# A change to a kernel

A Trainium2 kernel in raw Bass. Each change is traced through the code before it is run; then its result is given, and at the end why.

## The inputs

From the reference program:

~~~python
kernel_name = 'mk_cond_seq_d2_seqx_r8_58cd03'
~~~

The reference program's inputs, by name, type and shape:

~~~text
x: float32 [2, 512, 128]
cond_1024: float32 [2, 128]
L0_cond_ln1_g: float32 [128]
L0_cond_ln1_b: float32 [128]
L0_cond_ln2_g: float32 [128]
L0_cond_ln2_b: float32 [128]
L0_cond_ada_w: float32 [128, 768]
L0_cond_ada_b: float32 [768]
L0_cond_grid_wq: float32 [128, 128]
L0_cond_grid_wk: float32 [128, 128]
L0_cond_grid_wv: float32 [128, 128]
L0_cond_grid_wo: float32 [128, 128]
L0_cond_reg_wq: float32 [128, 128]
L0_cond_reg_wk: float32 [128, 128]
L0_cond_reg_wv: float32 [128, 128]
L0_cond_reg_wo: float32 [128, 128]
L0_cond_ent_wq: float32 [128, 128]
L0_cond_ent_wk: float32 [128, 128]
L0_cond_ent_wv: float32 [128, 128]
L0_cond_ent_wo: float32 [128, 128]
L0_cond_sem_wq: float32 [128, 128]
L0_cond_sem_wk: float32 [128, 128]
L0_cond_sem_wv: float32 [128, 128]
L0_cond_sem_wo: float32 [128, 128]
L0_cond_fus_wg: float32 [512, 4]
L0_cond_fus_bg: float32 [4]
L0_cond_fus_wo: float32 [128, 128]
L0_cond_ffn_w1: float32 [128, 512]
L0_cond_ffn_w2: float32 [512, 128]
L0_cond_ffn_w3: float32 [128, 512]
L1_cond_norm_g: float32 [128]
L1_cond_norm_b: float32 [128]
L1_cond_Wq: float32 [128, 128]
L1_cond_bq: float32 [128]
L1_cond_Wk: float32 [128, 128]
L1_cond_bk: float32 [128]
L1_cond_Wv: float32 [128, 128]
L1_cond_bv: float32 [128]
L1_cond_emb_W: float32 [128, 256]
L1_cond_emb_b: float32 [256]
L1_cond_sn_g: float32 [128]
L1_cond_sn_b: float32 [128]
L1_cond_out_W: float32 [128, 128]
L1_cond_out_b: float32 [128]
~~~

## The kernel

This version passes the check below. Parts that the changes do not touch are left out, as marked.

~~~python
from contextlib import ExitStack
import concourse.bass as bass
from concourse import mybir
F32 = mybir.dt.float32
BF16 = mybir.dt.bfloat16
ALU = mybir.AluOpType
ACT = mybir.ActivationFunctionType
AX = mybir.AxisListType
P = 128
B, S, D = 2, 512, 128
T = B * S
NT = T // P
QT = S // P
H, DH = 16, 8
G = 4
NG = H // G
F = 512
FT = F // P
SCALE = 1.0 / DH ** 0.5
TERMS = 6
DATA = TERMS * DH
HALF = P // 2
# ... lines 23 to 25 left out
CROWS = HALF - DATA
OUTS = 16 * 2 * 3
LOADS = 16 * 2 * 2
STEPS = 2 * B * NG
VW = 32
WARM = 15
WARM_S = 20
T_AT = (5, 7, 9, 11)
O_AT = (10, 11)
# ... lines 35 to 42 stand in the diff
W_WO, W_FWO, W_FWG, W_W1, W_W3, W_W2, W_QV, W_K, W_OUT, W_END = (
    0, 512, 640, 656, 1168, 1680, 2192, 2448, 2576, 2704)
def program(nc, x, pk_a, pk_b, pk_c, rows, cst_bf, stk_c, out):
    ctx = ExitStack()
    with ctx:
        def sb(name, shape, dt=F32):
            return ctx.enter_context(nc.sbuf_tensor(name, shape, dt))
        def sem(name):
            return ctx.enter_context(nc.semaphore(name))
        qk_dram = [[nc.dram_tensor(f"qk_{t}{s}", [B * NG, G, DH, TERMS, S], BF16).ap() for s in "kq"] for t in "gs"]
        x_sb = sb("x_sb", [P, NT, D])
        pa = sb("pa", [P, A_END])
        wb = sb("wb", [P, 1536])
# ... lines 56 to 58 left out
        stk = sb("stk", [P, 4, 2, G // 2, S], BF16)
        nxb = sb("nx", [P, B, S])
        nxs = sb("nxs", [P, B, S])
        vc = sb("vc", [P, 2, B * NG, QT, G * DH])
        vb = sb("vb", [P, 4, QT, G, VW])
        prod = sb("prod", [P, 5 * NT * D])
        parts_mem = sb("parts", [P, 4, 3, B, S], BF16)
        kv = sb("kv", [P, 5, 2, NT, D])
        ql = sb("ql", [P, 2, NT, D])
        o_sb = sb("o_sb", [P, 2, QT, B * NG + 1, G * DH])
        oev = sb("oev", [P, S])
        mneg = sb("mneg", [P, 2, G * QT])
        mres = sb("mres", [P, 2, G * QT])
        mprt = sb("mprt", [P, 2, QT, G, PARTS], BF16)
        mrow = sb("mrow", [G * 3, 2, S], BF16)
        orec = sb("orec", [P, QT * G])
        mv = sb("mv", [P, 4, NT, 2])
        bst = sb("bst", [P, NT, 6])
        rstd = sb("rstd", [P, 4, NT])
        mhalf = sb("mhalf", [P, NT])
        sil = sb("sil", [P, 4, B])
        silb = sb("silb", [P, B, P])
        ada = sb("ada", [P, 6, B])
        ga = sb("ga", [P, 3, B])
        ba = sb("ba", [P, 3, B])
        gr = sb("gr", [P, B, 2 * D])
        ls = sb("ls", [P, 5 * NT * H])
        lsm = sb("lsm", [P, 2, NT * H])
        wop = sb("wop", [P, B, 4, D + 4])
        a_buf = parts_mem[:, :, :, :, :].rearrange("p a b c d -> p (a b c d)")[:, 0:8192].bitcast(F32) \
            .rearrange("p (n g s) -> p n g s", n=2, g=G)
        kvf = kv[:, :, :, :, :].rearrange("p a b c d -> p (a b c d)")
        resid = [kvf[:, S * k:S * (k + 1)] for k in range(3)]
        xh1 = kvf[:, 2048:3072].rearrange("p (t d) -> p t d", t=NT)
        pv = prod[:, :].rearrange("p (n t d) -> p n t d", n=5, t=NT)
        o_loc = pv[:, 1:4:2]
        woT_sb = oev[:, :].rearrange("p (i c) -> p i c", i=4)
        ident = pa[:, A_ID:A_ID + P]
        hmask = pa[:, A_HM:A_HM + P]
        lmask = pa[:, A_LM:A_LM + 3 * NT]
        ident_b = cb[:, 0:P]
        def ident_h(half, f):
            return cb[HALF * half:HALF * (half + 1), P * (2 + f):P * (3 + f)]
        def diag_h(half, f):
            return cb[HALF * half:HALF * (half + 1), P * (4 + f):P * (5 + f)]
        oT_sb = kvf[:, 0:2048].rearrange("p (n i c) -> p n i c", n=QT, i=4)
        xh = kvf[:, 2048:3072].rearrange("p (t d) -> p t d", t=NT)
        nT = kvf[:, 3072:4096].rearrange("p (b s) -> p b s", b=B)
        th = kvf[:, 4096:5120].rearrange("p (n s) -> p n s", n=2)
        hv = kvf[:, 5120:6144].rearrange("p (n s) -> p n s", n=2)
        q_sb = kvf[:, 6144:7168].rearrange("p (t d) -> p t d", t=NT)
        v_sb = kvf[:, 7168:8192].rearrange("p (t d) -> p t d", t=NT)
        ctx_sb = kvf[:, 8192:8448].rearrange("p (b d) -> p b d", b=B)
        kx = kvf[:, 8448:9472].rearrange("p (b s) -> p b s", b=B)
# ... lines 113 to 121 left out
        gate_3 = small[:, 48:80].rearrange("p (k j c) -> p k j c", k=NT // 2, j=2)
        qmx = small[:, 96:224].rearrange("p (b c) -> p b c", b=B)
        qsm = small[:, 224:352].rearrange("p (b c) -> p b c", b=B)
        ksm = small[:, 352:368].rearrange("p (b c) -> p b c", b=B)
        cgb = small[:, 368:624].rearrange("p (b d) -> p b d", b=B)
        cgh = small[:, 624:880].rearrange("p (b d) -> p b d", b=B)
        OUT_BANKS = ((0, 1, 7), (2, 3, 4), (0, 1, 6), (0, 1, 7))
        OW = D + 4
        LAST = ((0, 1, 7), (2, 3, 4))
# ... lines 131 to 136 stand in the diff
          primed s_ready s_max split_step m_split mt_ready mt_evac st_ready st_free a_free o_evac ot_ready o_norm o_rec
          loc_scores loc_max loc_soft loc_exp loc_sum loc_inv loc_out
          woT woT_sb fold_mm fold_sb oT oT_sb p_mm logits gate_exp x1_step
          var2 rstd2 xh2_ready xT2 nx2 h_mm h_tanh h_v u_ready y_mm x2_done
          var3 rstd3 xh3_ready xT3 nx3 qv_mm k_mm q_max qv_ready q_exp k_max k_exp kt_mm kt_sb ctx_mm ctx_sb qT qT_sb
          yl_mm var4 rstd4 xh4_ready xT4 h4 h4_tanh u4 z_mm o_ready gb_ready""".split()
        sm = {n: sem(n) for n in names}
        load_done = [sem(f"load_done{u}") for u in range(4)]
# ... lines 145 to 156 left out
        def _(sp):
            xs = x.rearrange("b (t p) d -> b p t d", p=P)
            sp.dma_start(x_sb[:, 0:QT, :], xs[0]).then_inc(sm["x0_in"], 16)
            sp.dma_start(pa[:, 0:A_GW], pk_a[:, 0:A_GW]).then_inc(sm["pa_in"], 16)
            sp.dma_start(wb[:, 0:512], pk_b[:, 0:512]).then_inc(sm["wqk_in"], 16)
            sp.dma_start(x_sb[:, QT:NT, :], xs[1]).then_inc(sm["x1_in"], 16)
            sp.dma_start(wb[:, 512:1536], pk_b[:, 512:1536]).then_inc(sm["wb_in"], 16)
# ... lines 164 to 167 left out
            for half in range(2):
                sp.dma_start(stk_r[HALF * half + DATA:HALF * (half + 1), :], stk_c).then_inc(sm["cst_in"], 16)
            def parts_out(i):
                b, n = i // 4, i % 4
                ty, side = n // 2, n % 2
                dst = qk_dram[ty][side].rearrange("(b g) h d j q -> b (g h d) j q", b=B)[b]
                runs = ((5, 1, 0), (3, 2, 0), (0, 3, 0)) if side else ((0, 3, 0), (3, 2, 1), (5, 1, 2))
                for k, (j0, c, first) in enumerate(runs):
                    sp.wait_ge(sm[f"part{k + 1}"], i + 1)
                    src = parts_mem[:, n, first:first + (c if side else 1), b, :]
                    sp.dma_start(dst[:, j0:j0 + c, :], src if side else src.broadcast_to([P, c, S])) \
                        .then_inc(qk_out[ty][b], 16)
            def load(u, bg):
                for side in range(2):
                    src = qk_dram[u % 2][side].rearrange("n (p s) d j q -> n s (d j) p q", s=2)
                    for half in range(2):
                        sp.dma_start(stk[HALF * half:HALF * half + DATA, u, side, :, :], src[bg, half]) \
                            .then_inc(load_done[u], 16)
# ... lines 186 to 192 left out
            def neighbours():
                sp.wait_ge(sm["tok_act"], 3 * NT)
                for slot, to, at, edge, tile_to, tile_at in ((0, 1, 0, 0, 1, 0), (2, 0, 1, P - 1, 0, 1)):
                    far = P - 1 - edge
                    end = (NT - 1) * (edge > 0)
                    for dst, src in ((kv[to:to + BULK, slot], kv[at:at + BULK, 1]),
                                     (kv[to + BULK:to + P - 1, slot], kv[at + BULK:at + P - 1, 1]),
                                     (kv[edge:edge + 1, slot, :, tile_to:tile_to + NT - 1],
                                      kv[far:far + 1, 1, :, tile_at:tile_at + NT - 1]),
                                     (kv[edge:edge + 1, slot, :, end], kv[edge:edge + 1, 1, :, end])):
                        sp.dma_start(dst, src).then_inc(sm["kv_moved"], 16)
# ... lines 204 to 227 left out
            for pair in range(NT // 2):
                sp.wait_ge(sm["o_ready"], pair + 1)
                dst = out.rearrange("b (n t p) d -> p (b n) t d", n=2, p=P)
                sp.dma_start(dst[:, pair], x_sb[:, 2 * pair:2 * pair + 2, :]).then_inc(sm["out_done"], 16)
            sp.wait_ge(sm["out_done"], 16 * (NT // 2))
        @block.gpsimd
        def _(gp):
            link = chainer(gp, sm["gp_chain"])
            link(gp.memset(mhalf[:, :], -0.5))
            def inv_std(k, eps, t0, t1, var, ready):
                gp.wait_ge(*var)
                link(gp.tensor_scalar(rstd[:, k, t0:t1], mv[:, k, t0:t1, 1], eps, None, ALU.add))
                gp.tensor_tensor(rstd[:, k, t0:t1], rstd[:, k, t0:t1], mhalf[:, t0:t1], ALU.pow).then_inc(ready, 1)
            gp.memset(vb[:, :, :, :, :], 1.0).then_inc(sm["ones_set"], 1)
            inv_std(0, 1e-6, 0, QT, (sm["var1"], 1), sm["rstd1"])
# ... lines 243 to 252 stand in the diff
            l5 = ls[:, :].rearrange("p (n c) -> p n c", n=5)
            def spread_v(n):
                u, bg = n % 4, n // 2
                gp.tensor_copy(vb[:, u, :, :, 0:DH].rearrange("p k h c -> p k h c"),
                               vc[:, u % 2, bg].rearrange("p k (h c) -> p k h c", h=G)).then_inc(v_done[u], 1)
            def split(step):
                par = step % 2
                m = mneg[:, par, :].rearrange("p (q h) -> p q h", h=G)
                r = mres[:, par, :].rearrange("p (q h) -> p q h", h=G)
                gp.wait_ge(sm["s_max"], 16 * (step + 1))
# ... lines 263 to 266 left out
                gp.tensor_tensor(r, m, mprt[:, par, :, :, 0], ALU.subtract).then_inc(sm["split_step"], 1)
# ... lines 268 to 270 left out
                gp.tensor_tensor(mprt[:, par, :, :, 2], r, mprt[:, par, :, :, 1], ALU.subtract).then_inc(sm["m_split"], 1)
            gp.wait_ge(sm["ones_set"], 1)
            gp.wait_ge(sm["tok_act"], 2 * NT)
# ... lines 274 to 279 left out
            def local_products(n0, n1):
                for n in range(n0, n1):
                    ins = gp.tensor_tensor(pv[:, n], kv[:, n, 0], ql[:, 0 if n < 3 else 1], ALU.mult)
                link(ins)
            def local_halve(n0, n1, w):
                g = slice(n0 * NT * H, n1 * NT * H)
                link(gp.tensor_tensor(pg[:, g, 0:w], pg[:, g, 0:w], pg[:, g, w:2 * w], ALU.add))
            def local_weights(n):
                w = ls[:, n * NT * H:(n + 1) * NT * H].unsqueeze(2).broadcast_to([P, NT * H, DH])
                link(gp.tensor_tensor(pv[:, n].rearrange("p t (h d) -> p (t h) d", d=DH),
# ... lines 290 to 296 stand in the diff
                    local_products(3, 5)
                    local_halve(0, 3, 4)
                elif n == 2:
                    local_halve(3, 5, 4)
                    local_halve(0, 5, 2)
                    link(gp.tensor_tensor(ls[:, :].unsqueeze(2), pg[:, :, 0:1], pg[:, :, 1:2], ALU.add))
                    gp.tensor_tensor(lr, lr, lmask.unsqueeze(2).broadcast_to([P, 3 * NT, H]), ALU.add) \
                        .then_inc(sm["loc_scores"], 1)
                elif n == LOC_SOFT:
                    gp.wait_ge(sm["loc_max"], 1)
                    gp.tensor_tensor(l5[:, 0:3, :], l5[:, 0:3, :], lsm[:, 0:1, :].broadcast_to([P, 3, NT * H]), ALU.subtract)
                    gp.tensor_tensor(l5[:, 3:5, :], l5[:, 3:5, :], lsm[:, 1:2, :].broadcast_to([P, 2, NT * H]),
                                     ALU.subtract).then_inc(sm["loc_soft"], 1)
                elif n == LOC_SOFT + 2:
# ... lines 311 to 314 left out
                elif n == LOC_SOFT + 3:
                    local_weights(1)
                    local_weights(2)
                elif n == LOC_SOFT + 4:
                    local_weights(3)
                    local_weights(4)
                elif n == LOC_SOFT + 5:
# ... lines 322 to 324 left out
                elif n == LOC_SOFT + 6:
                    gp.wait_ge(sm["loc_inv"], 1)
                    for a in range(2):
                        o8 = o_loc[:, a].rearrange("p t (h d) -> p (t h) d", d=DH)
                        ins = gp.tensor_tensor(o8, o8, lsm[:, a, :].unsqueeze(2).broadcast_to([P, NT * H, DH]), ALU.mult)
# ... lines 330 to 338 left out
            gp.tensor_scalar(cgh, cond, 0.5, None, ALU.mult)
            link(gp.tensor_tensor(cgb, cond, rw[:, R_OB:R_OB + P].unsqueeze(1).broadcast_to([P, B, D]), ALU.mult))
            for b in range(B):
                inv_std(1, 1e-6, QT * b, QT * (b + 1), (sm["var2"], b + 1), sm["rstd2"])
            for b in range(B):
# ... lines 344 to 346 left out
                gp.tensor_tensor(xgb[:, t, :], x_sb[:, t, :], cgb[:, b:b + 1, :].broadcast_to([P, QT, D]), ALU.add) \
# ... lines 348 to 350 left out
        def max_evac(act, step, par):
            act.wait_ge(sm["mt_ready"], step + 1)
            act.activation(mrow[:, par, :], bank(7)[0:3 * G, 0:S // 2].bitcast(BF16), ACT.Copy).then_inc(sm["mt_evac"], 1)
        @block.scalar
        def _(act):
# ... lines 356 to 359 left out
            def nx1(b):
                act.wait_ge(sm["xT1"], b + 1)
                act.activation(nxb[:, b, :], bank(b), ACT.Identity, scale=ga[:, 0, b:b + 1],
                               bias=ba[:, 0, b:b + 1]).then_inc(sm["nx_ready"], 1)
            act.wait_ge(sm["ga_ready"], 1)
            nx1(0)
            act.wait_ge(sm["warmed"], 1)
            for i in range(9):
                if i < 8:
                    b, n = i // 4, i % 4
                    act.wait_ge(sm["qk_mm"], i + 1)
                    act.activation(parts_mem[:, n, 0, b, :], bank(4 + n), ACT.Copy, scale=SCALE if n % 2 else 1.0) \
                        .then_inc(sm["part1"], 1)
                if i >= 1:
                    b, n = (i - 1) // 4, (i - 1) % 4
                    act.wait_ge(sm["resid1"], i)
# ... lines 376 to 403 stand in the diff
                act.wait_ge(sm["ot_ready"], n + 1)
                act.activation(oev[:, :], bank(6), ACT.Copy).then_inc(sm["o_evac"], 1)
            def step(n):
                for kt in range(QT):
                    act.wait_ge(sm["a_free"], 4 * n + kt + 1)
                    for p in range(2):
                        act.wait_ge(sm["st_ready"], 8 * n + 2 * kt + p + 1)
                        act.activation(a_buf[:, kt % 2, 2 * p:2 * p + 2, :], ps[:, 2 + 2 * p:4 + 2 * p, :], ACT.Exp) \
# ... lines 412 to 452 left out
            def k_copy(b):
                act.wait_ge(sm["kt_mm"], b + 1)
                act.activation(kt_sb[:, QT * b:QT * (b + 1), :], bank(LAST[b][2]).rearrange("p (t d) -> p t d", t=QT),
                               ACT.Copy).then_inc(sm["kt_sb"], 1)
            def q_copy(b):
                act.wait_ge(sm["qT"], b + 1)
                act.activation(qT_sb[:, b, :], bank(LAST[b][0]), ACT.Copy).then_inc(sm["qT_sb"], 1)
# ... lines 460 to 465 left out
            def o_copy(t):
                act.wait_ge(sm["oT"], t + 1)
                act.activation(oT_sb[:, t % QT], bank(5 + t % 2 * 2).rearrange("p (i c) -> p i c", i=4), ACT.Copy) \
# ... lines 469 to 499 left out
        def _(dve):
            link = chainer(dve, sm["dve_chain"])
            def normalise(k, t, dst, src):
                return dve.tensor_scalar(dst, src, mv[:, k, t, 0:1], rstd[:, k, t:t + 1], ALU.subtract, ALU.mult)
            dve.memset(parts_mem[:, 0, 0, 0, :], 0.0).then_inc(sm["warm_in"], 1)
            def stats1(b):
                dve.wait_ge(sm[f"x{b}_in"], 16)
                for t in range(QT * b, QT * (b + 1)):
                    ins = dve.bn_stats(bst[:, t, :], x_sb[:, t, :])
                link(ins)
                for t in range(QT * b, QT * (b + 1)):
                    ins = dve.bn_aggr(mv[:, 0, t, :], bst[:, t, :])
                ins.then_inc(sm["var1"], 1)
            stats1(0)
            dve.wait_ge(sm["tanh_c"], 1)
            link(dve.scalar_tensor_tensor(sil[:, 1, :], sil[:, 0, :], 1.0, pa[:, C_COND:C_COND + B], ALU.add, ALU.mult))
            dve.tensor_scalar(sil[:, 2, :], sil[:, 1, :], 0.5, None, ALU.mult).then_inc(sm["siluT"], 1)
            dve.wait_ge(sm["var1"], 1)
            dve.wait_ge(sm["rstd1"], 1)
            for t in range(QT):
                normalise(0, t, xh1[:, t, :], x_sb[:, t, :]).then_inc(sm["xh1_ready"], 1)
            dve.wait_ge(sm["ada_mm"], 1)
            link(dve.tensor_tensor(ada[:, :, :], bank(2)[:, 0:12].rearrange("p (j b) -> p j b", b=B),
                                   pa[:, C_ADA:C_ADA + 6].unsqueeze(2).broadcast_to([P, 6, B]), ALU.add))
            sc = ada[:, 0:3, :]
            dve.scalar_tensor_tensor(ga[:, :, :], sc, 1.0,
                                     pa[:, C_GAIN:C_GAIN + 3].unsqueeze(2).broadcast_to([P, 3, B]), ALU.add, ALU.mult)
            link(dve.scalar_tensor_tensor(ba[:, :, :], sc, 1.0,
# ... lines 528 to 552 stand in the diff
                dve.wait_ge(sm["ot_ready"], n + 2)
                dve.reciprocal(orec[:, :].unsqueeze(2), t7[:, :, DH:DH + 1]).then_inc(sm["o_rec"], 1)
            def o_norm(n, ty, slot):
                t4d = bank(7).rearrange("p (q h c) -> p q h c", q=QT, c=VW)
                dve.wait_ge(sm["o_rec"], n + 1)
                dst = o_sb[:, ty, :, slot, :].rearrange("p q (h d) -> p q h d", d=DH)
                inv = orec[:, :].rearrange("p (q h) -> p q h", q=QT).unsqueeze(3).broadcast_to([P, QT, G, DH])
                dve.tensor_tensor(dst, t4d[:, :, :, 0:DH], inv, ALU.mult).then_inc(sm["o_norm"], 1)
            def fold(k):
                i, n, bk = ((0, 3, 6), (3, 1, 7))[k // 3]
                src = bank(bk)[:, 0:n * (D + 4)].rearrange("p (i c) -> p i c", i=n)
                b = k % 3
                if k == 0:
                    dve.wait_ge(sm["fold_mm"], 1)
                if b < B:
                    dve.tensor_tensor(wop[:, b, i:i + n, 0:D], src[:, :, 0:D],
                                      gr[:, b:b + 1, 0:D].broadcast_to([P, n, D]), ALU.mult)
                else:
                    ins = dve.tensor_copy(wop[:, :, i:i + n, D:D + 4],
                                          src[:, :, D:D + 4].unsqueeze(1).broadcast_to([P, B, n, 4]))
                if k == 5:
                    ins.then_inc(sm["fold_sb"], 1)
                    dve.wait_ge(sm["fold_sb"], 1)
                    dve.memset(bank(6), 1.0).then_inc(sm["primed"], 1)
            def gate_rows():
                dve.wait_ge(sm["gr_mm"], 1)
                dve.wait_ge(sm["rg_in"], 16)
                link(dve.tensor_tensor(gr[:, :, :], bank(6).rearrange("p (b c) -> p b c", b=B),
                                       rw[:, R_G:R_G + 256].unsqueeze(1).broadcast_to([P, B, 256]), ALU.add))
                dve.tensor_scalar(gr[:, :, D:2 * D], gr[:, :, D:2 * D], 0.5, None, ALU.mult).then_inc(sm["gr_ready"], 1)
# ... lines 583 to 592 stand in the diff
                    if ahead:
                        row_max(n + 2, r)
                    if r == 8:
                        o_inv(n)
                    if r == 9:
                        o_norm(n, (n + 1) % 2, (n + 1) // 2)
                    if n == LOC_SOFT and r == 3:
                        dve.wait_ge(sm["loc_scores"], 1)
                        link(dve.tensor_tensor(lsm[:, :, :], l5[:, 0:4:3, :], l5[:, 1:5:3, :], ALU.max))
# ... lines 602 to 610 left out
            def gate_logits(k):
# ... lines 612 to 616 left out
                dve.tensor_reduce(g, first3[:, :, D:OW, :], AX.X, ALU.add)
# ... lines 618 to 620 left out
                link(dve.tensor_reduce(gate_r[:, k, 0], g, AX.X, ALU.max))
                dve.tensor_tensor(g, g, gate_r[:, k, 0].unsqueeze(2).broadcast_to([P, 2, 4]), ALU.subtract) \
                    .then_inc(sm["logits"], 1)
            def x1_pair(k):
                g = gate[:, k]
                dve.wait_ge(sm["gate_exp"], k + 1)
                link(dve.tensor_reduce(gate_r[:, k, 1], g, AX.X, ALU.add))
                link(dve.reciprocal(gate_r[:, k, 1], gate_r[:, k, 1]))
                link(dve.tensor_tensor(g, g, gate_r[:, k, 1].unsqueeze(2).broadcast_to([P, 2, 4]), ALU.mult))
                for m in range(8):
# ... lines 631 to 634 left out
                    src = bank(OUT_BANKS[k][j])[:, OW * i:OW * i + D] if i < 3 else \
                        bank(OUT_BANKS[k][2])[:, OW * j:OW * j + D]
                    dve.scalar_tensor_tensor(x_sb[:, t, :], src, g[:, j, i:i + 1], x_sb[:, t, :], ALU.mult, ALU.add) \
                        .then_inc(sm["x1_step"], 1)
            def norm_stats(k, b, src, ready, done=0):
                for t in range(done, QT):
                    ins = dve.bn_stats(bst[:, QT * b + t, :], src[:, t, :])
                link(ins)
                for t in range(QT):
                    ins = dve.bn_aggr(mv[:, k, QT * b + t, :], bst[:, QT * b + t, :])
                ins.then_inc(ready, 1)
            def xhat(k, b, src, var, inv, ready):
                dve.wait_ge(inv, b + 1)
                dve.wait_ge(var, b + 1)
                for t in range(QT):
                    normalise(k, QT * b + t, xh[:, QT * b + t, :], src[:, t, :]).then_inc(ready, 1)
            def tiles(b):
                return x_sb[:, QT * b:QT * (b + 1), :]
# ... lines 653 to 656 left out
            def stats2(b):
                dve.wait_ge(sm["x1_step"], 16 * (b + 1))
                norm_stats(1, b, tiles(b), sm["var2"], done=2)
# ... lines 660 to 664 left out
            def ffn(b, f):
                n = FT * b + f
                dve.wait_ge(sm["h_tanh"], n + 1)
                dve.scalar_tensor_tensor(hv[:, n % 2], th[:, n % 2], 1.0, bank(2 + 2 * (n % 2)), ALU.add, ALU.mult) \
# ... lines 669 to 671 left out
                dve.tensor_tensor(u_sb[:, f, b, :], hv[:, n % 2], bank(3 + 2 * (n % 2)), ALU.mult).then_inc(sm["u_ready"], 1)
            def x2(b):
                dve.wait_ge(sm["y_mm"], b + 1)
                hb = xh[:, QT * b:QT * (b + 1), :]
                link(dve.tensor_tensor(hb, bank(6).rearrange("p (t d) -> p t d", t=QT),
                                       gr[:, b:b + 1, D:2 * D].broadcast_to([P, QT, D]), ALU.mult))
# ... lines 678 to 682 left out
            def k_max(b):
                k = ksm[:, b, :]
                dve.wait_ge(sm["k_mm"], b + 1)
                link(dve.tensor_reduce(k[:, 0:1], bank(LAST[b][2]), AX.X, ALU.max))
                link(dve.tensor_tensor(k[:, 1:2], k[:, 0:1], pa[:, C_BK:C_BK + 1], ALU.add))
                dve.tensor_tensor(k[:, 2:3], pa[:, C_BK:C_BK + 1], k[:, 1:2], ALU.subtract).then_inc(sm["k_max"], 1)
            def heads(b):
                return q_sb[:, QT * b:QT * (b + 1), :].rearrange("p t (h d) -> p (t h) d", d=DH)
            def q_max(b):
# ... lines 692 to 696 left out
                link(dve.tensor_reduce(qmx[:, b, :], heads(b), AX.X, ALU.max))
                dve.tensor_tensor(heads(b), heads(b), qmx[:, b, :].unsqueeze(2).broadcast_to([P, QT * H, DH]), ALU.subtract) \
# ... lines 699 to 702 left out
            def q_sums(b):
                dve.wait_ge(sm["q_exp"], b + 1)
                link(dve.tensor_reduce(qsm[:, b, :], heads(b), AX.X, ALU.add))
                link(dve.reciprocal(qsm[:, b, :], qsm[:, b, :]))
            def context(b):
# ... lines 708 to 710 left out
                dve.scalar_tensor_tensor(ctx_sb[:, b, :], bank(LAST[b][1])[:, 0:D], ksm[:, b, 4:5], hmask,
                                         ALU.mult, ALU.mult).then_inc(sm["ctx_sb"], 1)
            def stats4(b):
                dve.wait_ge(sm["yl_mm"], b + 1)
                yb = xh[:, QT * b:QT * (b + 1), :]
                link(dve.tensor_tensor(yb.rearrange("p t (h d) -> p (t h) d", d=DH),
                                       bank(LAST[b][2]).rearrange("p (g d) -> p g d", d=DH),
                                       qsm[:, b, :].unsqueeze(2).broadcast_to([P, QT * H, DH]), ALU.mult))
# ... lines 719 to 721 left out
            def silu4(b):
                dve.wait_ge(sm["h4_tanh"], b + 1)
                dve.scalar_tensor_tensor(t4[:, b, :], t4[:, b, :], 1.0, hT[:, b, :], ALU.add, ALU.mult) \
                    .then_inc(sm["u4"], 1)
            def result(b):
                dve.wait_ge(sm["gb_ready"], b + 1)
                for half in range(2):
                    t = slice(QT * b + 2 * half, QT * b + 2 * half + 2)
                    dve.wait_ge(sm["z_mm"], 2 * b + half + 1)
                    z = bank(LAST[b][1 - half])[:, 0:2 * D].rearrange("p (t d) -> p t d", t=2)
                    ins = dve.tensor_tensor(xh[:, t, :], z, cgh[:, b:b + 1, :].broadcast_to([P, 2, D]), ALU.mult)
                link(ins)
                for half in range(2):
                    t = slice(QT * b + 2 * half, QT * b + 2 * half + 2)
                    dve.tensor_tensor(x_sb[:, t, :], xh[:, t, :], xgb[:, t, :], ALU.add).then_inc(sm["o_ready"], 1)
# ... lines 737 to 781 left out
        def _(pe):
# ... lines 783 to 785 left out
            for _ in range(WARM):
                ins = pe.matmul(bank(0), parts_mem[:, 0, 0, 0, 0:P], parts_mem[:, 0, 0, 0, :], start=True, stop=True)
# ... lines 788 to 794 left out
            def transposes(bk, src, dst, ready, base):
                for t in range(QT):
                    pe.wait_ge(ready, base + t + 1)
                    ins = pe.transpose(bank(bk)[:, P * t:P * (t + 1)], src[:, base + t, :], ident)
                ins.then_inc(dst, 1)
            transposes(0, xh1, sm["xT1"], sm["xh1_ready"], 0)
            def gate_row_product():
                pe.wait_ge(sm["pg_in"], 16)
                pe.wait_ge(sm["silb_ready"], 1)
                pe.wait_ge(sm["resid1"], 7)
                for b in range(B):
                    ins = pe.matmul(bank(6)[:, 256 * b:256 * (b + 1)], silb[:, b, :], pa[:, A_GW:A_GW + 256],
                                    start=True, stop=True)
                ins.then_inc(sm["gr_mm"], 1)
            def qk_product(i):
                b, n = i // 4, i % 4
                pe.wait_ge(sm["nx_ready"], b + 1)
# ... lines 812 to 851 stand in the diff
            def wo_transposes():
                pe.wait_ge(sm["wo_in"], 16)
# ... lines 854 to 860 stand in the diff
                    dst = bank(6 + i // 3)[:, (D + 4) * (i % 3):(D + 4) * (i % 3 + 1)]
                    pe.matmul(dst[:, 0:D], woT_sb[:, i, :], wc[:, W_FWO:W_FWO + D], start=True, stop=True)
                    ins = pe.matmul(dst[:, D:D + 4], woT_sb[:, i, :], wc[:, W_FWG + 4 * i:W_FWG + 4 * (i + 1)],
                                    start=True, stop=True)
                ins.then_inc(sm["fold_mm"], 1)
# ... lines 866 to 874 stand in the diff
                    ins.then_inc(sm["s_ready"], 1)
# ... lines 876 to 882 stand in the diff
            def score_t(step, kt, h):
                u, half, pair = step % 4, h % 2, h // 2
                at = HALF * half
                if half == 1:
                    pe.wait_ge(sm["st_free"], 8 * step + 2 * kt + pair + 1)
                ins = pe.matmul(bank(2 + h), stk[at:at + MROW + PARTS, u, 0, pair, P * kt:P * (kt + 1)],
                                stk[at:at + MROW + PARTS, u, 1, pair, :], start=True, stop=u % 2 == 1)
                if u % 2 == 1 and half == 0:
                    ins.then_inc(sm["st_ready"], 1)
            def score_t_diag(step, kt, h, f):
                half = h % 2
                if step % 2 == 0:
                    ins = pe.matmul(bank(2 + h)[:, P * kt:P * (kt + 1)], ident_h(half, f), diag_h(half, f),
                                    start=False, stop=f == 1)
                    if half == 0 and f == 1:
                        ins.then_inc(sm["st_ready"], 1)
            def weighted(step, kt, half):
                u = step % 4
                if half == 0:
# ... lines 902 to 905 left out
                q = slice(S // 2 * half, S // 2 * (half + 1))
                for h in range(G):
                    ins = pe.matmul(bank(6)[VW * h:VW * (h + 1), q], vb[:, u, kt, h, :],
                                    a_buf[:, kt % 2, h, q], start=kt == 0 and half == 0, stop=kt == QT - 1 and half == 1)
                if half == 1:
# ... lines 911 to 920 left out
            def max_t(step):
                pe.wait_ge(sm["m_split"], step + 1)
                if step >= 2:
                    pe.wait_ge(sm["o_norm"], step - 1)
                elif step == 1:
                    pe.wait_ge(sm["mt_evac"], 1)
                for q in range(QT):
                    ins = pe.transpose(bank(7)[0:PARTS * G, HALF * q:HALF * (q + 1)].bitcast(BF16),
                                       mprt[:, step % 2, q].rearrange("p h c -> p (h c)"), ident_b)
                ins.then_inc(sm["mt_ready"], 1)
            pe.wait_ge(sm["cb_in"], 16)
# ... lines 932 to 952 stand in the diff
                score_t(0, 0, h)
                for f in range(2):
                    score_t_diag(0, 0, h, f)
            def out_t(t):
                b, q = t // QT, t % QT
                if t == 0:
                    pe.wait_ge(sm["loc_out"], 1)
                    pe.wait_ge(sm["s_max"], 16 * STEPS)
                elif t == QT:
                    pe.wait_ge(sm["o_norm"], STEPS + 1)
                elif t not in (1, QT + 1):
# ... lines 964 to 968 left out
                for i, src in enumerate(srcs):
                    ins = pe.transpose(bank((t % 2, 5 + t % 2 * 2)[b])[:, P * i:P * (i + 1)], src, ident)
                ins.then_inc(sm["oT"], 1)
            def out_product(t):
# ... lines 973 to 976 left out
                elif k >= 2:
                    pe.wait_ge(sm["x1_step"], 8 if k == 2 else 24)
                    pe.wait_ge(sm["o_evac"], STEPS + 1)
                for i in range(4):
                    bk, c = (OUT_BANKS[k][j], OW * i) if i < 3 else (OUT_BANKS[k][2], OW * j)
                    ins = pe.matmul(bank(bk)[:, c:c + OW], oT_sb[:, t % QT, i, :], wop[:, t // QT, i, :],
                                    start=True, stop=True)
                ins.then_inc(sm["p_mm"], 1)
            def score_pair(n, kt, j):
# ... lines 986 to 991 left out
                if ahead:
                    score(*s)
                if more:
                    score_t(*t)
                for f in range(2):
                    if ahead:
                        score_diag(*s, f)
# ... lines 999 to 1003 left out
                elif n == STEPS - 1 and r in O_AT:
                    out_product(O_AT.index(r))
            def step(n):
                for kt in range(QT):
                    if kt == 0 and n + 2 < STEPS:
                        pe.wait_ge(load_done[(n + 2) % 4], LOADS * ((n + 2) // 4 + 1))
# ... lines 1010 to 1015 left out
                    if kt == 0 and n + 1 < STEPS:
                        max_t(n + 1)
# ... lines 1018 to 1073 left out
            def last_product(b):
                pe.wait_ge(sm["u4"], b + 1)
                for half in range(2):
                    for j in range(2):
                        t = 2 * half + j
                        ins = pe.matmul(bank(LAST[b][1 - half])[:, P * j:P * (j + 1)], t4[:, b, P * t:P * (t + 1)],
# ... lines 1080 to 1148 left out
def _constants():
    import numpy as np
    bf = mybir.dt.np(BF16)
    tok = np.arange(S)
    tile, at = tok // P, tok % P
    kside = np.zeros((BIAS, S), np.float32)
    qside = np.zeros((BIAS, S), np.float32)
# ... lines 1156 to 1163 left out
    stk_c = np.zeros((CROWS, 4, 2, G // 2, S), np.float32)
# ... lines 1165 to 1171 left out
    halves = [np.concatenate([m[HALF * f:HALF * (f + 1)]] * 2, 0) for m in (eye, diag) for f in range(2)]
    cst_bf = np.concatenate([eye, diag] + halves, 1)
# ... lines 1174 to 1181 left out
def kernel(**inputs):
# ... lines 1183 to 1193 left out
    cols = np.stack([l0["ln1_g"], l0["ln2_g"], l1["sn_g"], l0["ln1_b"], l0["ln2_b"], l1["sn_b"], l1["norm_g"], l1["norm_b"],
                     l1["bk"], cond[0], cond[1], block(ab, 1), block(ab, 4), block(eb, 0), block(ab, 0), block(ab, 3),
# ... lines 1196 to 1211 left out
    args.append(nc.dram_tensor("out", (B, S, D), F32, kind="ExternalOutput").ap())
# ... lines 1213 to 1215 left out
~~~

## The check

Each version is built for the chip and then run in the instruction-level simulator with its race detector on. The run must end, and the outputs must be finite and agree with the reference within bounds. A version can fail by a data race, a semaphore race, a deadlock, NaN or inf, wrong values, a read of memory that it has not written, or a refusal by the build. The simulator fills memory that was never written with NaN and refuses most reads of bytes that still belong to an earlier tile.

## Change 1, to the kernel above

~~~diff
--- before.py
+++ after.py
@@ -35,8 +35,8 @@
 BULK = 112
 HEADS = (1, 0, 3, 2)
 LOC_SOFT = 4
-WO_EVAC = 11
-MT_EVAC = 17
+WO_AT, FOLD_AT, MT_AT = 4, 6, 11
+TOKENS = 2 * NT + NT // 2
 C_GAIN, C_BIAS, C_NG, C_NB, C_BK, C_COND, C_ADA, C_END = 0, 3, 6, 7, 8, 9, 11, 17
 A_W, A_ID, A_GW, A_HM, A_LM, A_END = (C_END + n for n in (0, 768, 896, 1152, 1280, 1304))
 R_G, R_BQ, R_BV, R_OB, R_COND, R_FB, R_END = 0, 256, 384, 512, 640, 896, 900
@@ -131,6 +131,12 @@
         ps = ctx.enter_context(nc.psum_tensor("ps", [P, 8, 512], F32))
         def bank(i):
             return ps[:, i, :]
+        def lead_bank(r):
+            return r % 2 + 2 * (r // 2 % 2)
+        def token_bank(j):
+            return 2 + j if j < 4 else 4 + j % 2
+        def token_done(j):
+            return 2 * min(j, NT) + max(j - NT, 0)
         names = """warm_in warmed x0_in x1_in pa_in pg_in wqk_in wb_in wo_in wc_in rg_in rw_in cb_in cst_in grid0_out sem0_out
           grid1_out sem1_out kv_moved out_done dve_chain act_chain gp_chain tanh_c siluT silb_ready ada_mm gr_mm ga_ready gr_ready var1 rstd1 xh1_ready xT1
           nx_ready nxs_ready qk_mm part1 resid1 part2 part3 tok_mm tok_act ones_set
@@ -243,10 +249,13 @@
             gp.wait_ge(sm["siluT"], 1)
             gp.tensor_copy(silb[:, :, :], sil[:, 2, :].unsqueeze(2).broadcast_to([P, B, P])).then_inc(sm["silb_ready"], 1)
             inv_std(0, 1e-6, QT, NT, (sm["var1"], 2), sm["rstd1"])
-            gp.wait_ge(sm["rstd1"], 2)
-            for t in range(QT, NT):
-                gp.tensor_scalar(xh1[:, t, :], x_sb[:, t, :], mv[:, 0, t, 0:1], rstd[:, 0, t:t + 1], ALU.subtract, ALU.mult) \
-                    .then_inc(sm["xh1_ready"], 1)
+            for n in range(4):
+                i = 4 + n
+                gp.wait_ge(sm["part2"], i + 1)
+                gp.wait_ge(sm["resid1"], i + 1)
+                gp.wait_ge(sm["part3"], i)
+                gp.tensor_tensor(parts_mem[:, n, 2, 1, :], resid[n % 3], parts_mem[:, n, 1, 1, :], ALU.subtract) \
+                    .then_inc(sm["part3"], 1)
             gp.wait_ge(sm["nx_ready"], 2)
             for par in range(2):
                 gp.tensor_copy(nxs[:, :, par::2], nxb[:, :, 1 - par::2]).then_inc(sm["nxs_ready"], 1)
@@ -290,7 +299,7 @@
                                       kv[:, n, 1].rearrange("p t (h d) -> p (t h) d", d=DH), w, ALU.mult))
             def local_part(n):
                 if n == 0:
-                    gp.wait_ge(sm["tok_act"], 4 * NT)
+                    gp.wait_ge(sm["tok_act"], token_done(TOKENS))
                     gp.wait_ge(sm["kv_moved"], 16 * 8)
                     local_products(0, 3)
                 elif n == 1:
@@ -376,28 +385,33 @@
                     act.activation(parts_mem[:, n, 1, b, :], resid[(i - 1) % 3], ACT.Copy).then_inc(sm["part2"], 1)
                 if i == 3:
                     nx1(1)
+            def wo_evac():
+                act.wait_ge(sm["woT"], 1)
+                act.activation(woT_sb, bank(7).rearrange("p (i c) -> p i c", i=4), ACT.Copy).then_inc(sm["woT_sb"], 1)
             for t in range(NT):
                 act.wait_ge(sm["tok_mm"], t + 1)
-                bk = bank(2 + t % 4)
+                bk = bank(token_bank(t))
                 act.activation(ql[:, :, t, :], bk[:, 0:256].rearrange("p (a d) -> p a d", a=2), ACT.Copy, scale=SCALE) \
                     .then_inc(sm["tok_act"], 1)
                 act.activation(vc[:, :, NG * (t // QT):NG * (t // QT + 1), t % QT, :],
                                bk[:, 256:512].rearrange("p (a g c) -> p a g c", a=2, g=NG), ACT.Copy) \
                     .then_inc(sm["tok_act"], 1)
+                if t == 3 + WO_AT:
+                    wo_evac()
             act.wait_ge(sm["part3"], 8)
-            for j in range(NT, 3 * NT):
+            for j in range(NT, TOKENS):
                 act.wait_ge(sm["tok_mm"], j + 1)
-                src = bank(2 + j % 4)
+                src = bank(token_bank(j))
                 if j < 2 * NT:
                     dst = kv[:, 1:4:2, :, j - NT, :]
                     act.activation(dst, src.rearrange("p (n a d) -> p n a d", n=2, a=2), ACT.Copy).then_inc(sm["tok_act"], 1)
                 else:
-                    act.activation(kv[:, 4, :, j - 2 * NT, :], src[:, 0:256].rearrange("p (a d) -> p a d", a=2), ACT.Copy) \
+                    t = 2 * (j - 2 * NT)
+                    act.activation(kv[:, 4, :, t:t + 2, :], src.rearrange("p (t a d) -> p a t d", t=2, a=2), ACT.Copy) \
                         .then_inc(sm["tok_act"], 1)
-                if j == WO_EVAC:
-                    act.wait_ge(sm["woT"], 1)
-                    act.activation(woT_sb, bank(7).rearrange("p (i c) -> p i c", i=4), ACT.Copy).then_inc(sm["woT_sb"], 1)
-                if j == MT_EVAC:
+                if j == 3 + WO_AT:
+                    wo_evac()
+                if j == 3 + MT_AT:
                     max_evac(act, 0, 0)
             def o_evac(n):
                 act.wait_ge(sm["a_free"], 4 * n + 2)
@@ -528,25 +542,30 @@
                                           pa[:, C_BIAS:C_BIAS + 3].unsqueeze(2).broadcast_to([P, 3, B]), ALU.add, ALU.mult))
             dve.tensor_tensor(ba[:, :, :], ba[:, :, :], ada[:, 3:6, :], ALU.add).then_inc(sm["ga_ready"], 1)
             stats1(1)
-            for i in range(9):
-                if i < 8:
-                    b, n = i // 4, i % 4
-                    dve.wait_ge(sm["part1"], i + 1)
-                    if i >= 3:
-                        dve.wait_ge(sm["part3"], i - 2)
-                    dve.scalar_tensor_tensor(resid[i % 3], bank(4 + n), SCALE if n % 2 else 1.0, parts_mem[:, n, 0, b, :],
-                                             ALU.mult, ALU.subtract).then_inc(sm["resid1"], 1)
-                if i >= 1:
-                    b, n = (i - 1) // 4, (i - 1) % 4
+            def second_norm():
+                dve.wait_ge(sm["var1"], 2)
+                dve.wait_ge(sm["rstd1"], 2)
+                for t in range(QT, NT):
+                    normalise(0, t, xh1[:, t, :], x_sb[:, t, :]).then_inc(sm["xh1_ready"], 1)
+            for i in range(8):
+                b, n = i // 4, i % 4
+                dve.wait_ge(sm["part1"], i + 1)
+                if i >= 3:
+                    dve.wait_ge(sm["part3"], i - 2)
+                dve.scalar_tensor_tensor(resid[i % 3], bank(4 + n), SCALE if n % 2 else 1.0, parts_mem[:, n, 0, b, :],
+                                         ALU.mult, ALU.subtract).then_inc(sm["resid1"], 1)
+                if 1 <= i <= 4:
                     dve.wait_ge(sm["resid1"], i)
                     dve.wait_ge(sm["part2"], i)
-                    dve.tensor_tensor(parts_mem[:, n, 2, b, :], resid[(i - 1) % 3], parts_mem[:, n, 1, b, :], ALU.subtract) \
-                        .then_inc(sm["part3"], 1)
+                    dve.tensor_tensor(parts_mem[:, i - 1, 2, 0, :], resid[(i - 1) % 3], parts_mem[:, i - 1, 1, 0, :],
+                                      ALU.subtract).then_inc(sm["part3"], 1)
+                if i == 2:
+                    second_norm()
             def row_max(step, r):
                 if r == 0 and step >= 2:
                     dve.wait_ge(sm["m_split"], step - 1)
                 dve.wait_ge(sm["s_ready"], 16 * step + r + 1)
-                dve.tensor_reduce(mneg[:, step % 2, r:r + 1], bank(r % 2), AX.X, ALU.max, negate=True) \
+                dve.tensor_reduce(mneg[:, step % 2, r:r + 1], bank(lead_bank(r) if step < 2 else r % 2), AX.X, ALU.max, negate=True) \
                     .then_inc(sm["s_max"], 1)
             def o_inv(n):
                 t7 = bank(7).rearrange("p (n c) -> p n c", c=VW)
@@ -583,10 +602,11 @@
             for step in range(2):
                 for r in range(4 * G):
                     row_max(step, r)
-                    if step == 0 and r == 1:
+                    k = 16 * step + r - 2 * FOLD_AT - 2
+                    if k == 3 - 2 * FOLD_AT:
                         gate_rows()
-                    if step == 1 and 4 <= r < 10:
-                        fold(r - 4)
+                    if 0 <= k < 6:
+                        fold(k)
             def step_max(n):
                 ahead = n + 2 < STEPS
                 for r in range(4 * G):
@@ -812,40 +832,29 @@
                 if i >= 4:
                     pe.wait_ge(sm["resid1"], i - 3)
                 pe.matmul(bank(4 + n), wb[:, P * n:P * (n + 1)], nxb[:, b, :], start=True, stop=True).then_inc(sm["qk_mm"], 1)
-            def token_product(j, halves=(0, 1)):
-                dst = bank(2 + j % 4)
-                if halves[0] == 0:
-                    if j == 0:
-                        pe.wait_ge(sm["ga_ready"], 1)
-                    elif 2 <= j < 4:
-                        pe.wait_ge(sm["resid1"], 3 + j)
-                    elif j >= 4:
-                        done = j - 3
-                        pe.wait_ge(sm["tok_act"], 2 * min(done, NT) + max(done - NT, 0))
-                b, q = j % NT // QT, j % QT
-                side, c = (nxb, 512 * (1 + j // NT)) if j < 2 * NT else (nxs, 1280)
-                for half in halves:
-                    ins = pe.matmul(dst[:, 256 * half:256 * (half + 1)], side[:, b, P * q:P * (q + 1)],
-                                    wb[:, c + 256 * half:c + 256 * (half + 1)], start=True, stop=True)
-                if halves[-1] == 1 or j >= 2 * NT:
-                    ins.then_inc(sm["tok_mm"], 1)
-            def token_unit(k):
-                if k < 24:
-                    token_product(4 + k // 2, (k % 2,))
-                else:
-                    token_product(k - 8, (0,))
+            def token_product(j):
+                dst = bank(token_bank(j))
+                if j == 0:
+                    pe.wait_ge(sm["ga_ready"], 1)
+                elif 2 <= j < 4:
+                    pe.wait_ge(sm["resid1"], 3 + j)
+                elif j >= 4:
+                    pe.wait_ge(sm["tok_act"], token_done(j - 1))
+                for half in range(2):
+                    t, c = (j % NT, 512 * (1 + j // NT) + 256 * half) if j < 2 * NT else (2 * (j - 2 * NT) + half, 1280)
+                    side = nxb if j < 2 * NT else nxs
+                    ins = pe.matmul(dst[:, 256 * half:256 * (half + 1)], side[:, t // QT, P * (t % QT):P * (t % QT + 1)],
+                                    wb[:, c:c + 256], start=True, stop=True)
+                ins.then_inc(sm["tok_mm"], 1)
             pe.wait_ge(sm["wqk_in"], 16)
             for i in range(4):
                 qk_product(i)
             transposes(1, xh1, sm["xT1"], sm["xh1_ready"], QT)
-            pe.wait_ge(sm["wb_in"], 16)
-            for j in range(2):
-                token_product(j)
             for i in range(4, 8):
                 qk_product(i)
-            for j in range(2, 4):
+            pe.wait_ge(sm["wb_in"], 16)
+            for j in range(3):
                 token_product(j)
-            gate_row_product()
             def keep_warm(bk, n):
                 for _ in range(n):
                     pe.matmul(bank(bk)[:, 0:2 * P], ident_b, cb[:, 0:2 * P], start=True, stop=True)
@@ -854,7 +863,7 @@
                 for i in range(4):
                     ins = pe.transpose(bank(7)[:, P * i:P * (i + 1)], wc[:, W_WO + P * i:W_WO + P * (i + 1)], ident)
                 ins.then_inc(sm["woT"], 1)
-            def fold():
+            def wo_fold():
                 pe.wait_ge(sm["woT_sb"], 1)
                 pe.wait_ge(sm["gr_ready"], 1)
                 for i in range(4):
@@ -866,9 +875,11 @@
             def score(step, r):
                 u, half, q, pair = step % 4, r % 2, r // G, r % G // 2
                 at = HALF * half
-                dst = bank(r % 2)
-                if 16 * step + r >= 2:
+                dst = bank(lead_bank(r) if step < 2 else r % 2)
+                if step >= 2:
                     pe.wait_ge(sm["s_max"], 16 * step + r - 1)
+                elif half == 0 and 16 * step + r >= 4:
+                    pe.wait_ge(sm["s_max"], 16 * step + r - 2)
                 ins = pe.matmul(dst, stk[at:at + MROW, u, 1, pair, P * q:P * (q + 1)], stk[at:at + MROW, u, 0, pair, :],
                                 start=True, stop=u % 2 == 1)
                 if u % 2 == 1:
@@ -876,7 +887,8 @@
             def score_diag(step, r, f):
                 half, q = r % 2, r // G
                 if step % 2 == 0:
-                    ins = pe.matmul(bank(r % 2)[:, P * q:P * (q + 1)], ident_h(half, f), diag_h(half, f),
+                    ins = pe.matmul(bank(lead_bank(r) if step < 2 else r % 2)[:, P * q:P * (q + 1)],
+                                    ident_h(half, f), diag_h(half, f),
                                     start=False, stop=f == 1)
                     if f == 1:
                         ins.then_inc(sm["s_ready"], 1)
@@ -932,21 +944,32 @@
             keep_warm(0, WARM_S)
             pe.wait_ge(sm["cst_in"], 32)
             pe.wait_ge(sm["nxs_ready"], 2)
-            for step in range(2):
-                pe.wait_ge(load_done[step], LOADS)
-                for r in range(4 * G):
-                    score(step, r)
-                    for f in range(2):
-                        score_diag(step, r, f)
-                    token_unit(16 * step + r)
-                    if step == 0 and r == 12:
-                        wo_transposes()
-                    if step == 1 and r == 1:
-                        fold()
-                    if step == 1 and r == 10:
-                        pe.wait_ge(sm["fold_sb"], 1)
-                        max_t(0)
-            pe.wait_ge(sm["tok_act"], 4 * NT)
+            def lead_pair(i):
+                n, r = i // 8, 2 * i % 16
+                if r == 0:
+                    pe.wait_ge(load_done[n], LOADS)
+                if i == 1:
+                    pe.wait_ge(sm["tok_act"], token_done(2))
+                score(n, r)
+                score(n, r + 1)
+                for f in range(2):
+                    score_diag(n, r, f)
+                    score_diag(n, r + 1, f)
+            for i in range(4 * G):
+                lead_pair(i)
+                token_product(3 + i)
+                if i == 0:
+                    gate_row_product()
+                if i == WO_AT:
+                    wo_transposes()
+                if i == FOLD_AT:
+                    wo_fold()
+                if i == MT_AT:
+                    pe.wait_ge(sm["fold_sb"], 1)
+                    max_t(0)
+            token_product(TOKENS - 1)
+            pe.wait_ge(sm["tok_act"], token_done(TOKENS))
+            pe.wait_ge(sm["s_max"], 2 * 4 * G)
             for h in HEADS:
                 if h % 2 == 1:
                     pe.wait_ge(m_done[0][h // 2], 32)
~~~

### Trace

1. Hunks in order.
 - Constants: WO_AT, FOLD_AT, MT_AT = 4, 6, 11; TOKENS = 20; WO_EVAC and MT_EVAC are gone.
 - Helpers: `lead_bank` (banks 0-3), `token_bank` (2-5, then 4/5), `token_done` (`tok_act` counts).
 - GpSimd: the `xh1` tiles 4-7 leave; `parts_mem[:, n, 2, 1, :]` and `part3` 5-8 arrive.
 - `local_part(0)`: waits `token_done(TOKENS)`.
 - ScalarE: new token banks, 20 products, paired `kv[:, 4]` copies, moved `wo_evac` and `max_evac`.
 - DVE: `second_norm`, shorter `part3` loop, `row_max` banks, `gate_rows` and `fold` slots.
 - PE: whole-product `token_product`, order of startup work, `wo_fold`, `score` waits and banks, `lead_pair`.

2. Does the move of the second normalisation close a cycle? DVE at i=2 needs `part1` 3 and `part2` 2. ACT gives both by its own i=2, needing `qk_mm` 3 and `resid1` 2. `second_norm` then waits `var1` 2 (stats1(1) is earlier on DVE) and `rstd1` 2 (GpSimd, which waits on nothing later first). It increments `xh1_ready` to 8. PE transposes into bank 1, `xT1` becomes 2, and ACT's `nx1(1)` at i=3 proceeds. DVE i=4 needs `part1` 5, which needs `nx_ready` 2. No cycle. `mv` and `rstd` are both covered by waits.

3. `part3` now has two writers. DVE makes 1-4 (at i=1..4, tile i-1, batch 0). GpSimd n=0 waits `part2` 5, `resid1` 5 and `part3` 4, then makes 5. The first GpSimd increment is therefore behind all four DVE ones, and n=1..3 wait 5, 6, 7, their own. The increments are totally ordered. Operands are fp32 and bf16 in SBUF, so GpSimd may use them, no PSUM being touched.

4. Are the `resid` slots reused safely? DVE i=7 writes resid[1], last used by i=4. It waits `part3` 5, incremented by the GpSimd read, which itself followed `part2` 5, the ACT read. i=5 waits 3 and i=6 waits 4, both DVE's own, each made after the matching `part2`. GpSimd n=3 reads resid[0] with `(7)%3`=1 expected: the code says `resid[n % 3]`. For n=0, i=4, DVE wrote resid[4 % 3] = resid[1], but GpSimd reads `resid[0]`.

5. Checking that index against every trip. ACT uses `resid[(i - 1) % 3]` where its i-1 is the part index: part 4 → 1, part 5 → 2, part 6 → 0, part 7 → 1. DVE writes `resid[i % 3]` with i the part index: the same. GpSimd has `i = 4 + n` and `resid[n % 3]`: part 4 → 0, part 5 → 1, part 6 → 2, part 7 → 0. All four differ. So step 4's claim that the GpSimd read covers resid[1] is corrected: it reads another slot.

6. What does resid[0] hold at n=0? Part 3 wrote it (3 % 3 = 0); part 6 overwrites it. DVE i=6 waits only `part1` 7 and `part3` 4. GpSimd n=0 waits `part2` 5, `resid1` 5, `part3` 4. Nothing orders the GpSimd read of resid[0] against the DVE write at i=6, whose `resid1` value would be 7. For n=1 the read is resid[1]: DVE i=7 waits `part3` 5, which n=0 gives, while n=1 waits `resid1` 6 and `part3` 5. Again nothing orders read against write 7. For n=2 the read is resid[2], written by part 5 and not rewritten later: stale but ordered. For n=3 the read is resid[0], holding part 6, ordered by `resid1` 8.

7. Effect on values: the third bf16 part of batch 1 becomes a wrong residual minus the second part. The wrong residual is of the size of the first rounding error, about 2^-9 of a q or k value, so scores shift slightly. That could be small or large against the bounds; the race in step 6 does not depend on it. A detector that judges ordering by semaphores reports unordered accesses whatever their timing.

8. Does any hidden ordering close the pair n=0 against DVE i=6? DVE i=6 needs `part1` 7, from ACT i=6. ACT i=6 comes after ACT i=5, the producer of `part2` 5, but that orders only the start of GpSimd's read, not its end. At i=6 the DVE loop prints no other wait than this and `part3` 4. `qk_product(6)` waits `resid1` 3. Open.

9. Token banks: products 0,1,2,3 use banks 2,3,4,5, then 4/5 alternate. Product j≥4 waits `token_done(j - 1)`, i.e. products 0..j-2 evacuated: j=4 waits 6, j=9 waits 16, j=19 waits 26. `lead_pair(1)` waits 4 before banks 2 and 3. Closed.

10. Lead rows: r=4 waits `s_max` 2 (rows 0,1 of banks 0,1); step 1 r=0 waits 14, rows 12,13 being in banks 0,1; step 2 r=0 waits 31. `score_t` into bank 2 waits 32. `row_max` uses the same bank formula. Closed.

11. Slot 4: product 16 places tiles 0 and 1 at columns 0 and 256, each (a d); the copy "p (t a d) -> p a t d" matches. Total `tok_act` is 16+8+4 = 28 = `token_done(20)`. Neighbours wait 24, reached.

12. Side work: `gate_rows` at row 5, after PE's i=0. `wo_transposes` after product 7, ACT evacuates at t=7. `wo_fold` at i=6; DVE folds rows 14-19; `fold_sb` is available by pair 9, before i=11. `max_t(0)` follows product 14 and ACT evacuates at j=14. Product 17 waits 24, from ACT after that. No cycle in the printed lines.

13. Weighing: the wrong slot index in the GpSimd `part3` lines is certain. Its first consequence is a read of resid[0] that nothing orders with DVE's write for part 6, and of resid[1] with the write for part 7. Wrong third parts would follow, but they are second and small. The forecast is a data race on the residual buffers.

Verdict before the run: it fails with a data race (chance of passing: 3 in 100).

### Result

The version failed with a data race.

~~~text
RaceCondition: Single-core race (core 0)
WRITE(kv) without proper synchronization with prior op READ(kv) which is Pool instruction #13, but this WRITE is only synchronized with Pool instructions through #12.
Prior Instruction I-309 :  PL TensorTensor wait:S[part3]>=4 out=[dt.bfloat16@parts_set+2560:[[12288, 128], [1, 512]]] in=[dt.float32@kv_set:[[10240, 128], [1, 512]], dt.bfloat16@parts_set+1536:[[12288, 128], [1, 512]]] op=AluOpType.subtract  update:S[part3]++1
Current Instruction I-1219 : DVE TensorScalarPtr wait:S[part3]>=4 out=[dt.float32@kv_set:[[10240, 128], [1, 512]]] in=[dt.float32@ps_set+3072:[[4096, 128], [1, 512]], 1, dt.bfloat16@parts_set+6656:[[12288, 128], [1, 512]]] op0=AluOpType.mult reverse0=False op1=AluOpType.subtract reverse1=False apply_transpose=False is_tensor_scalar_addr=False is_scalar_tensor_tensor=True is_tensor_tensor_scan=False negate_second_output=False  update:S[resid1]++1
~~~

## Trying a fix

Steps 5 and 6 found this fault. I-309 is GpSimd's n=0 subtraction reading `resid[0]` at `kv_set` offset 0; I-1219 is DVE's i=6 write there from bank 6 (3072). Both wait `part3` 4, so neither orders the other. The slot must follow part index `i`.

~~~diff
--- before.py
+++ after.py
@@ -255,5 +255,5 @@
                 gp.wait_ge(sm["resid1"], i + 1)
                 gp.wait_ge(sm["part3"], i)
-                gp.tensor_tensor(parts_mem[:, n, 2, 1, :], resid[n % 3], parts_mem[:, n, 1, 1, :], ALU.subtract) \
+                gp.tensor_tensor(parts_mem[:, n, 2, 1, :], resid[i % 3], parts_mem[:, n, 1, 1, :], ALU.subtract) \
                     .then_inc(sm["part3"], 1)
             gp.wait_ge(sm["nx_ready"], 2)
~~~

Parts 4 to 7 now read slots 1, 2, 0, 1, as DVE and ScalarE use them. DVE's write for part 7 waits `part3` 5, which GpSimd gives after reading part 4; parts 5 and 6 are not overwritten before ScalarE's `part3` 8 wait. No count changes. The remaining risk is a second fault in the reordered startup or its left-out lines, though the printed bank and semaphore counts agree, so a pass is likely. Chance of passing: 86 in 100.

The patched version passed the check.

The pass bears out the index fix: GpSimd now reads the slot that DVE filled for the same part, so the fault is cured, in the simulator only; no chip ran the patched version. No wait was added, and the move of batch 1's third parts to GpSimd stays, as does the move of the second normalisation to DVE. The other printed users of `resid` already index by part, so no further printed place needs mending.

## Why change 1 failed

A reader must take the slot that was filled for its own part, and a slot may be rewritten only once its last read is ordered before the write, as by a wait that covers an increment made by that reader or ordered after it. A wait for an earlier count does not by itself order the two. The rule comes from the message and the code's waits.

In the first kernel DVE computed each third part itself, using `resid[(i - 1) % 3]`. Its wait for `part3` at `i - 2` covered the part that had last used the slot.

A chip would be harmed: the Trainium skill's architecture page calls the engines independent processors, and the index picks the wrong residual on any schedule. The size of the output error is not run.

The trace in hindsight. The forecast of a data race was right. Step 5 decided it by tabulating the slots for parts 4 to 7, and step 6 named the pair reported. Step 4's claim that the GpSimd read covers `resid[1]` was already corrected in step 5.

The recounts of steps 11 and 12 hold: `token_done(20)` is 28, `gate_rows` falls at row 5 and the folds at rows 14 to 19. Step 6's second pair, the n=1 read of `resid[1]` against the i=7 write, follows from the code but was not reported; in the patched version n=1 reads `resid[2]`, so it is gone. Step 8's open ordering question is settled by the message. Step 7's value error remains not run. The pass supports steps 2 and 9 to 12 in the simulator only.

To carry over. When part of a loop over rotating slots moves to another engine with a new loop variable, tabulate the slot each engine uses for every part, then check that each slot's next write is ordered after the moved reader, by that reader's own increment or by one ordered after it.
